# A change to a kernel

A Trainium2 kernel in Tile for eight cores. Each change is traced through the code before it is run; then its result is given, and at the end why.

## The inputs

From the reference program:

~~~python
kernel_name = 'mk_recurrent_d1_jaxref_r4_0cc78c'
_drawn_inputs = setup_float32
def setup_float32(seed: int=0):
    np.random.seed(seed)
    _w = jnp.asarray
    def _L0_attn_setup():
        import jax, jax.numpy as jnp
        import numpy as np
        B, S, D = (2, 512, 1024)
        NH, NKV = (32, 8)
        HD = D // NH
        NREP = NH // NKV
        SCALE = HD ** (-0.5)
        key = jax.random.key(0)
        kx, kq, kk, kv, ko = jax.random.split(key, 5)
        s = 0.02
        return {'x': jax.random.normal(kx, (B, S, D), dtype=jnp.float32), 'wq': jax.random.normal(kq, (D, NH * HD), dtype=jnp.float32) * s, 'wk': jax.random.normal(kk, (D, NKV * HD), dtype=jnp.float32) * s, 'wv': jax.random.normal(kv, (D, NKV * HD), dtype=jnp.float32) * s, 'wo': jax.random.normal(ko, (NH * HD, D), dtype=jnp.float32) * s}
    _L0_attn_in = _L0_attn_setup()
    def _L0_ffn_setup():
        import jax, jax.numpy as jnp
        import numpy as np
        B, S, D, O, E, R = (2, 1024, 1024, 1024, 8, 16)
        TOP_K = 2
        SCALING = 32.0 / 16.0
        key = jax.random.key(0)
        k = jax.random.split(key, 6)
        x = jax.random.normal(k[0], (B, S, D), dtype=jnp.float32)
        W_base = jax.random.normal(k[1], (O, D), dtype=jnp.float32) * 0.02
        b_base = jax.random.normal(k[2], (O,), dtype=jnp.float32) * 0.02
        W_router = jax.random.normal(k[3], (E, D), dtype=jnp.float32) * 0.01
        lora_A = jax.random.normal(k[4], (E, R, D), dtype=jnp.float32) * (1.0 / np.sqrt(D))
        lora_B = jax.random.normal(k[5], (E, O, R), dtype=jnp.float32) * 0.02
        return {'x': x, 'W_base': W_base, 'b_base': b_base, 'W_router': W_router, 'lora_A': lora_A, 'lora_B': lora_B}
    _L0_ffn_in = _L0_ffn_setup()
    _d = {'L0_attn_x': _L0_attn_in['x'], 'L0_attn_wq': _L0_attn_in['wq'], 'L0_attn_wk': _L0_attn_in['wk'], 'L0_attn_wv': _L0_attn_in['wv'], 'L0_attn_wo': _L0_attn_in['wo'], 'L0_ffn_W_base': _L0_ffn_in['W_base'], 'L0_ffn_b_base': _L0_ffn_in['b_base'], 'L0_ffn_W_router': _L0_ffn_in['W_router'], 'L0_ffn_lora_A': _L0_ffn_in['lora_A'], 'L0_ffn_lora_B': _L0_ffn_in['lora_B']}
    _x0 = _d['L0_attn_x']
    _d['L0_attn_x'] = jax.random.normal(jax.random.fold_in(jax.random.key(0), 1), (2, 2048, 1024), dtype=_x0.dtype)
    del _x0
    return _d
def setup_float32(seed=0):
    import zlib
    import numpy as np
    out = dict(_drawn_inputs(seed))
    spreads = {}
    factors = {'L0_attn_wq': 8.0,
     'L0_attn_wk': 8.0,
     'L0_attn_wv': 3.862,
     'L0_attn_wo': 3.914,
     'L0_ffn_W_base': 4.694,
     'L0_ffn_b_base': 25.433,
     'L0_ffn_W_router': 8.0,
     'L0_ffn_lora_A': 8.0,
     'L0_ffn_lora_B': 8.0}
    for name, (base, spread) in spreads.items():
        noise = np.random.default_rng([zlib.crc32(name.encode()), seed]).standard_normal(out[name].shape)
        drawn = base * np.exp(spread * noise) if base else spread * noise
        out[name] = jnp.asarray(drawn.astype(out[name].dtype))
    for name, factor in factors.items():
        out[name] = (out[name] * factor).astype(out[name].dtype)
    return out
def setup_inputs():
    return {k: jnp.asarray(v).astype(jnp.bfloat16) for k, v in setup_float32(0).items()}
~~~

## The kernel

This version passes the check below. Parts that the changes do not touch are left out, as marked.

~~~python
import concourse.bass as bass
import concourse.tile as tile
from concourse import mybir
BF = mybir.dt.bfloat16
F32 = mybir.dt.float32
U32 = mybir.dt.uint32
AF = mybir.ActivationFunctionType
ALU = mybir.AluOpType
AX = mybir.AxisListType
ALL = ("core_a", "core_b", "hbm")
GROUP = [list(range(8))]
SCALE = 32.0 ** -0.5
SHIFT = 70.0 / SCALE
NEG = -1.0e30
WARM = 2
LOW = 1.0e-30
LASTPM = 1.001
def input_shard_spec():
    return {
        "L0_attn_wq": (None, ALL),
        "L0_attn_wk": (None, ALL),
        "L0_attn_wv": (None, ALL),
        "L0_ffn_W_base": (ALL, None),
        "L0_ffn_b_base": (ALL,),
        "L0_ffn_lora_B": (None, ALL, None),
    }
def kernel(tc, ins, outs):
# ... lines 28 to 33 left out
    with ExitStack() as es:
        pool = lambda name, bufs: es.enter_context(tc.sbuf_pool(name=name, bufs=bufs))
        cst = pool("cst", 1)
        big = pool("big", 3)
        wk2 = pool("wk2", 2)
        ft = pool("ft", 5)
        sm = pool("sm", 2)
# ... lines 41 to 44 left out
        def T(p, shape, dt, name, tag=None):
            return p.tile(shape, dt, name=name, tag=tag or name)
        E = mybir.EngineType
# ... lines 48 to 50 left out
        def load_x(p):
            if p < 3:
                nc.sync.dma_start(out=xo[p][:], in_=x[bass.ds(row0 + p * 512, 128), :])
            else:
                for b in range(2):
                    nc.sync.dma_start(out=xo[p][64 * b:64 * b + 64, :], in_=x[bass.ds(pid * 64 + 2048 * b + 1536, 64), :])
        def halves_x():
            for b in range(2):
                for n in range(2):
                    nc.sync.dma_start(out=xo[3][64 * n:64 * n + 64, 512 * b:512 * b + 512], in_=x[bass.ds(pid * 64 + 2048 * b + 1536, 64), 512 * n:512 * n + 512])
# ... lines 61 to 65 left out
        nc.sync.dma_start(out=wq[:], in_=ins["L0_attn_wq"][:, :].rearrange("(k p) c -> p k c", p=128))
        wb_in = T(wk2, [128, 1024], BF, "wb_in", tag="yo")
        lb_in = T(cst, [128, 8, 16], BF, "lb_in")
        bcol = T(cst, [128, 1], BF, "bcol")
        la_in = T(wk2, [128, 1024], BF, "la_in", tag="yo")
        wr_in = T(ft, [8, 1024], BF, "wr_in", tag="f")
        def gate_load(t):
            nc.gpsimd.memset(t, 0.0)
        def base_loads():
            gate_load(wb_in[:, 0:1])
            nc.sync.dma_start(out=wb_in[:], in_=ins["L0_ffn_W_base"][:, :])
            nc.sync.dma_start(out=lb_in[:], in_=ins["L0_ffn_lora_B"][:, :, :].rearrange("e o r -> o e r"))
            nc.sync.dma_start(out=bcol[:], in_=ins["L0_ffn_b_base"][:].rearrange("(o a) -> o a", a=1))
        def lora_loads():
            gate_load(xo[2][:, 0:1])
            load_x(2)
            nc.sync.dma_start(out=la_in[:], in_=ins["L0_ffn_lora_A"][:, :, :].flatten_outer_dims())
            nc.sync.dma_start(out=wr_in[:], in_=ins["L0_ffn_W_router"][:, :])
            load_x(3)
        wo = T(cst, [128, 8, 1024], BF, "wo")
        def const(shape, dt, name, fill, *sels, eng=None):
            t = T(cst, shape, dt, name)
            (eng or nc.gpsimd).memset(t[:], fill)
            for pattern, cmp, v, base, cm, rows in sels:
                nc.gpsimd.affine_select(out=t[rows, :], in_=t[rows, :], pattern=pattern, compare_op=cmp, fill=v, base=base, channel_multiplier=cm)
            return t
        def zeros(shape, name, eng):
            t = T(cst, shape, BF, name)
            fl = t[:]
            if len(shape) == 3:
                fl = fl.rearrange("p a b -> p (a b)")
            eng.memset(fl.bitcast(U32), 0)
            return t
# ... lines 99 to 103 left out
        KT = [zeros([128, 4, 128], f"KT{b}", nc.vector) for b in range(2)]
        mbt = [zeros([128, 4, 128], f"mbt{b}", nc.vector) for b in range(2)]
        KA = [T(cst, [128, 2048], BF, f"KA{b}") for b in range(2)]
        for b in range(2):
            nc.gpsimd.memset(KA[b][:].bitcast(U32), 0x3F803F80)
        QA = [[None, None], [None, None]]
        V = [T(cst, [128, 16, 34], BF, f"V{b}") for b in range(2)]
        xT = [T(cst, [128, 9, 128], BF, f"xT{p}") for p in range(4)]
        RS = [T(cst, [128, 2], F32, f"RS{p}") for p in range(4)]
        VAL, VE, STT = {}, {}, {}
        def own_t(p, ks):
            if ks[0] == 0:
                PTR[p] = T(ps_s, [128, 8, 128], BF, "ptr", tag="pS")
            pt = PTR[p]
            for k in ks:
                nc.tensor.transpose(pt[:, k, :], xo[p][:, 128 * k:128 * k + 128], ident[:])
            nc.scalar.copy(xT[p][:, ks[0]:ks[-1] + 1, :], pt[:, ks[0]:ks[-1] + 1, :])
        PTR = {}
        def stat_half(p, h):
            if h == 0:
                STT[p] = T(sm, [128, 2, 6], F32, "st")
            nc.vector.bn_stats(STT[p][:, h, :], xo[p][:, 512 * h:512 * h + 512])
        def stat_pow(p):
            mv = T(sm, [128, 2], F32, "mv")
            nc.vector.bn_aggr(mv[:], STT[p][:])
            vals = T(cst, [128, 3], F32, f"vals{p}")
            ve = T(cst, [128, 1], F32, f"ve{p}")
            nc.vector.tensor_scalar(ve[:], mv[:, 1:2], 1e-5, None, op0=ALU.add)
            nc.gpsimd.tensor_tensor(vals[:, 1:2], ve[:], mhalf[:], op=ALU.pow)
            nc.vector.tensor_copy(vals[:, 0:1], mv[:, 0:1])
            nc.vector.tensor_copy(S9[p][:, 6:7], vals[:, 0:1])
            VAL[p], VE[p] = vals, ve
        def s9_step(p, n):
            vals, s9 = VAL[p], S9[p]
            if n == 0:
                nc.vector.tensor_tensor(vals[:, 2:3], VE[p][:], vals[:, 1:2], op=ALU.mult)
            elif n == 1:
                nc.vector.tensor_copy(s9[:, 0:3], vals[:])
            else:
                nc.vector.tensor_tensor(s9[:, 3:6], vals[:], s9[:, 0:3], op=ALU.subtract)
        def stat_rows(p, early=False):
            pt = T(ps_s, [128, 128], BF, "ptr1", tag="pS") if early else T(ps_m, [128, 128], BF, "ptr1", tag="m")
            nc.tensor.transpose(pt[:], S9[p][:], ident[:])
            return pt
        def stat_copy(p, pt):
            nc.vector.tensor_copy(xT[p][:, 8, :], pt[:])
        def stat_rs(p):
            nc.vector.tensor_copy(RS[p][:, 0:1], VAL[p][:, 1:2])
            nc.vector.tensor_scalar(RS[p][:, 1:2], VAL[p][:, 1:2], 0.5, None, op0=ALU.mult)
        def gather(*pairs, before=None, between=None, middle=None):
            with tc.collective(replica_groups=GROUP, shared_outs=[d[:] for d, _ in pairs], sems=len(pairs)) as cc:
# ... lines 155 to 158 left out
                for n, (dst, src) in enumerate(pairs):
                    incs.append(cc.remote_dma_broadcast_einops(dst[:].rearrange("p r k t -> p r (k t)"), src[:].rearrange("p k t -> p (k t)"), remote_sem=sems[n], repeat="R p f -> S p R f"))
                    if n == 0 and between is not None:
                        between()
                if middle is not None:
                    middle[0]()
                for n, (dst, src) in enumerate(pairs):
                    cc.wait_inc(sems[n], incs[n], acquire=[dst[:]])
                    if n == 0 and middle is not None:
                        middle[1]()
        xall = [T(big, [128, 8, 9, 128], BF, f"xa{p}", tag="big") for p in range(3)]
        C = {}
        w9 = T(cst, [128, 192], BF, "w9")
        wbT = T(cst, [128, 10, 128], BF, "wbT")
        def sum_columns(srcT, n, name):
            o9 = T(cst, [n, 128], BF, name)
            nc.vector.memset(o9[:].bitcast(U32), 0)
            pcs = T(ps_m, [n, 1], F32, "pcs", tag="m")
            for k in range(8):
                nc.tensor.matmul(pcs[:], srcT(k), onesq[:, 0:1], start=(k == 0), stop=(k == 7))
            cs = T(sm, [n, 1], F32, name + "s")
            nc.vector.tensor_scalar(cs[:], pcs[:], -1.0, None, op0=ALU.mult)
            nc.vector.tensor_copy(o9[:, 0:1], cs[:])
            nc.vector.tensor_copy(o9[:, 3:4], cs[:])
            nc.vector.tensor_tensor(o9[:, 6:7], cs[:], o9[:, 0:1], op=ALU.subtract)
            return o9
        def weight_sums():
            pc = T(ps_m, [128, 192], F32, "pc", tag="m")
            for k in range(8):
                nc.tensor.matmul(pc[:, 128:192], onesq[:], wkv[:, k, :], start=(k == 0), stop=(k == 7))
            for k in range(8):
                nc.tensor.matmul(pc[:, 0:128], onesq[:], wq[:, k, :], start=(k == 0), stop=(k == 7))
            return pc
        def weight_rows(pc):
            chi = T(cst, [128, 192], BF, "chi")
            nc.vector.tensor_copy(chi[:], pc[:])
            clo = T(cst, [128, 192], F32, "clo")
            nc.vector.tensor_tensor(clo[:], pc[:], chi[:], op=ALU.subtract)
            nc.vector.tensor_scalar(clo[:], clo[:], C["cB"][:], None, op0=ALU.mult)
            nc.vector.scalar_tensor_tensor(w9[:], chi[:], C["cA"][:], clo[:], op0=ALU.mult, op1=ALU.add)
        wball = T(cst, [128, 8, 10, 128], BF, "wball")
        laT = T(cst, [128, 9, 136], BF, "laT")
        PASS, LAT = 0.263, 0.22
        clk = {"pe": 0.0, "act": 0.0, "dve": 0.0}
        slots = [0.0, 0.0]
        INF = 1.0e9
        owner = [None]
        deferred = []
        def pe(us):
            clk["pe"] += us
        def dve(us, after=None):
            t = max(clk["dve"], clk["pe"] + LAT if after is None else after) + us
            clk["dve"] = t
            return t
        def act(us, after=None):
            t = max(clk["act"], clk["pe"] + LAT if after is None else after) + us
            clk["act"] = t
            return t
        def copy(out_, in_, act_us, dve_us, after=None):
            base = clk["pe"] + LAT if after is None else after
            if max(clk["act"], base) + act_us < max(clk["dve"], base) + dve_us:
                nc.scalar.copy(out_, in_)
                return act(act_us, after)
            nc.vector.tensor_copy(out_, in_)
            return dve(dve_us, after)
        def take():
            i = min((0, 1), key=lambda j: slots[j])
            slots[i] = INF
            return i
        def free(t, i):
            slots[i] = t + LAT
        def close():
            owner[0] = None
        QS, RB, KVS, QT, MT, KVT = {}, {}, {}, {}, {}, {}
        LATE = []
        def tok(p, b, k):
            return xall[p][:, :, k, 64 * b:64 * b + 64] if p == 3 else xall[p][:, 4 * b:4 * b + 4, k, :]
        def project_kv(p, pre=None):
# ... lines 237 to 267 left out
            for k in range(4 if pre is not None else 0, 9):
                for b in range(2):
                    nc.tensor.matmul(pkv[64 * b:64 * b + 64, :], wkv[:, k, :] if k < 8 else w9[:, 128:192], tok(p, b, k), start=(k == 0), stop=(k == 8))
                if k % 3 == 2 and k < 8 and pre is None:
                    yield 3, None, 0
            close()
            kvs = T(wk2, [128, 512], BF, "kvs")
            def spread_kt(b):
                kr = slice(64 * b, 64 * b + 32)
                for g in range(4):
                    nc.vector.tensor_copy(KT[b][32 * g:32 * g + 32, g, :], kvs[kr, 0:128])
                dve(0.4)
            def spread(b):
                kr = slice(64 * b, 64 * b + 32)
                nc.vector.tensor_copy(KA[b][0:32, c], kvs[kr, :])
                nc.vector.tensor_copy(KA[b][64:96, c], kvs[kr, :])
                dve(0.4)
            for b in range(2):
                r = slice(64 * b, 64 * b + 64)
                nc.vector.tensor_tensor(kvs[r, :], pkv[r, :], rb[b][r, :], op=ALU.mult)
                t = dve(0.6)
                if p == 0 and b == 0:
                    spread_kt(0)
            free(t, sl)
# ... lines 292 to 294 left out
            else:
                LATE.extend([lambda: spread(0), lambda: spread_kt(1), lambda: spread(1)])
            KVS[p], KVT[p] = kvs, t
        def project_v(p):
            yield 1, "small", KVT[p]
            sl = take()
            kvs = KVS[p]
            pv = T(ps_m, [128, 4, 4, 32], BF, "pvt", tag="m")
            for j in range(4):
                nc.tensor.transpose(pv[:, j, :, :].rearrange("t a d -> t (a d)"), kvs[:, 128 * j:128 * j + 128], ident[:])
            for bb in range(2):
                nc.vector.tensor_copy(V[bb][:, 4 * p:4 * p + 4, 0:32], pv[:, :, 2 * bb + 1, :])
            free(dve(0.3), sl)
        def project_q(p, b, pre=None):
# ... lines 309 to 316 left out
            for k in range(4 if pre is not None else 0, 9):
                nc.tensor.matmul(pq[:], wq[:, k, :] if k < 8 else w9[:, 0:128], tok(p, b, k), start=(k == 0), stop=(k == 8))
                if k % 3 == 2 and k < 8 and pre is None:
                    yield 3, None, 0
            close()
            qs = T(wk2, [128, 512], BF, f"qs{b}")
            nc.vector.tensor_tensor(qs[:], pq[:], RB[b, p][:], op=ALU.mult)
            t = dve(0.6)
            if sl is not None:
                free(t, sl)
            for h in range(4):
                if p == 0 and b == 1:
                    nc.gpsimd.tensor_copy(QA[b][h // 2][64 * (h % 2):64 * (h % 2) + 32, c], qs[32 * h:32 * h + 32, :])
                elif p < 3:
# ... lines 331 to 336 left out
        def standin(p, b):
            qs = QS[b, p]
            c = slice(512 * p, 512 * p + 512)
            mx = T(sm, [128, 4, 4], F32, "mx")
            first = p == 0 and b == 0
            if first:
                sa = T(ps_s, [128, 1024], F32, "psxa", tag="pS")
            groups = [(0,), (1,), (2, 3)] if p == 0 else [(0, 1), (2, 3)]
            todo = []
            for grp in groups:
                small = not first or grp[0] == 2
                yield 1, "small" if small else None, QT[b, p]
                sl = take() if small else None
                diag = p == 0 and grp[0] == 0
                nk = 128 if diag else 64
                n = len(grp) * 4 * nk
                if not small:
                    ps = sa[:, 512 * grp[0]:512 * grp[0] + n]
                else:
                    ps = T(ps_m, [128, n], F32, "psx", tag="m")[:]
                ps = ps.rearrange("p (a h k) -> p a h k", h=4, k=nk)
                for j, i in enumerate(grp):
                    nc.tensor.matmul(ps[:, j], qs[:, 128 * i:128 * i + 128], KT[b][:, :, 0:nk], start=True, stop=True)
                def reduce(grp=grp, ps=ps, diag=diag, sl=sl):
                    if diag:
                        tmp = T(ft, [128, 4, 128], F32, "tmpm", tag="f")
                        nc.vector.tensor_tensor(tmp[:], ps[:, 0], cmask[:].rearrange("p (o q) -> p o q", o=1).to_broadcast([128, 4, 128]), op=ALU.add)
                        nc.vector.tensor_reduce(mx[:, 0, :], tmp[:], axis=AX.X, op=ALU.max)
                        dve(0.6)
                    else:
                        nc.vector.tensor_reduce(mx[:, grp[0]:grp[0] + len(grp), :], ps, axis=AX.X, op=ALU.max)
                    t = dve(0.6)
                    if sl is not None:
                        free(t, sl)
                if first:
                    todo.append(reduce)
                else:
                    reduce()
            for fn in todo:
                fn()
            yield from shift_rows(p, b, mx, SHIFT)
        def shift_rows(p, b, mx, shift):
# ... lines 379 to 389 left out
            for h in range(4):
                r = 64 * (h % 2) + 32
                if p == 0 and h % 2:
                    nc.scalar.copy(QA[b][h // 2][r:r + 1, c], pm[32 * h:32 * h + 1, :])
                else:
                    nc.vector.tensor_copy(QA[b][h // 2][r:r + 1, c], pm[32 * h:32 * h + 1, :])
            t = dve(1.35)
            free(t, sl)
            MT[p, b] = t + LAT
        def exact_rows(p, b):
            mx = T(sm, [128, 4, 4], F32, "mx")
# ... lines 401 to 420 left out
        PT = {}
        def units_of(p, b):
            us = []
            for kb in range(4 * p):
                for pr in range(2):
                    us.append([(kb, pr, 0, 0)])
            d = 4 * p
            us += [[(d, pr, 0, 0)] for pr in range(2)]
            us += [[(d + 3, pr, 384, 0), (d + 1, pr, 128, 128)] for pr in range(2)]
            us += [[(d + 2, 0, 256, 0), (d + 2, 1, 256, 256)]]
            return us
        def scores(p, b, unit):
            pS = T(ps_s, [128, 2, 512], F32, "pS")
            P = T(ptp, [128, 2, 512], BF, "P")
            diag = []
            for kb, pr, off, at in unit:
                n = 512 - off
                mask = p == 0 and kb == 0
                for g in range(2):
                    r = slice(64 * g, 64 * g + 64)
                    nc.tensor.matmul(pS[:, g, at:at + n], KA[b][r, 128 * kb:128 * kb + 128], QA[b][pr][r, 512 * p + off:512 * p + 512], start=True, stop=not mask, tile_position=(64 * g, 0))
                if mask:
                    for g in range(2):
                        r = slice(64 * g, 64 * g + 64)
                        nc.tensor.matmul(pS[:, g, 0:128], MA[r, :], MB[r, :], start=False, stop=True, tile_position=(64 * g, 0))
                if kb >= 4 * p:
                    diag.append(at)
                for g in range(2):
                    PT[p, b, kb, 2 * pr + g] = (P, g, at - off)
            nc.scalar.activation(P[:], pS[:], AF.Exp, scale=SCALE)
            if not diag:
                return None
            def clamp():
                n = len(diag)
                st = diag[1] - diag[0] if n == 2 else 128
                v = P[:].rearrange("p g (c q) -> p g c q", q=st)[:, :, 0:n, 0:128]
                nc.vector.tensor_tensor(v, v, dmask[:].rearrange("p (a c q) -> p a c q", a=1, c=1).to_broadcast([128, 2, n, 128]), op=ALU.min)
            return clamp
        def values(p, b, unit):
            if unit[0][0] == 0 and unit[0][1] == 0:
                if b == 0:
                    if p < 3:
                        attT[p] = T(wk2, [128, 2, 512], BF, "attT")
                    else:
                        attT[p] = T(wk2, [128, 2, 8, 66], BF, "attT3", tag="attT")
                        nc.vector.memset(attT[p][:, :, :, 64:66], 0.0)
                acc[0] = T(ps_o, [128, 2, 4, 33], F32, "po")
                acc[1] = T(ps_o, [128, 2, 4, 33], F32, "pl")
                for t in range(2):
                    nc.tensor.matmul(acc[t][:].rearrange("p i h d -> p (i h d)"), zero[:], wq[:].rearrange("p k c -> p (k c)")[:, 0:264], start=True, stop=False)
            d = 4 * p
            for kb, pr, off, at in unit:
                for i in range(off // 128, 4):
                    for h in (2 * pr, 2 * pr + 1):
                        P, g, sh = PT[p, b, kb, h]
                        c = sh + 128 * i
                        nc.tensor.matmul(acc[i // 2][:, i % 2, h, :], P[:, g, c:c + 128], V[b][:, kb, 0:33], start=False, stop=(h == 3 and ((kb == d + 1 and i == 1) or (kb == d + 2 and i == 3))))
        AT = {}
        def normalise(p, b, parts):
            if (p, b) not in AT:
                AT[p, b] = (T(wk2, [128, 4, 4, 32], BF, "at"), T(sm, [128, 4, 4, 1], F32, "rl"))
            at, rl = AT[p, b]
            for i in parts:
                sl = slice(2 * i, 2 * i + 2)
                nc.vector.reciprocal(rl[:, sl], acc[i][:, :, :, 32:33])
                nc.vector.tensor_tensor(at[:, sl], acc[i][:, :, :, 0:32], rl[:, sl].to_broadcast([128, 2, 4, 32]), op=ALU.mult)
        def to_features(p, b, t, parts):
            yield 0.5 * len(parts), "small", t
            sl = take()
            at, rl = AT[p, b]
            c = slice(256 * parts[0], 256 * parts[-1] + 256)
            pa = T(ps_m, [128, 256 * len(parts)], BF, "pa", tag="m")
            for i in range(2 * len(parts)):
                nc.tensor.transpose(pa[:, 128 * i:128 * i + 128], at[:, 2 * parts[0] + i, :, :].rearrange("p h d -> p (h d)"), ident[:])
            last = (p, b) == (3, 1) and parts[-1] == 1 and not exact
            def running_min():
                nc.vector.tensor_tensor(flag[:], flag[:], rl[:].rearrange("p a b c -> p (a b c)"), op=ALU.min)
            if last:
                running_min()
                low = T(sm, [128, 1], F32, "low")
                nc.vector.tensor_reduce(low[:], flag[:], axis=AX.X, op=ALU.min)
                nc.vector.tensor_scalar(attT[p][:, b, :, 64], low[:].to_broadcast([128, 8]), LOW, None, op0=ALU.is_lt)
            if p < 3:
                nc.vector.tensor_copy(attT[p][:, b, c], pa[:])
            else:
                nc.vector.tensor_copy(attT[p][:, b, 4 * parts[0]:4 * parts[-1] + 4, 0:64], pa[:].rearrange("p (r t) -> p r t", t=64))
            free(dve(0.35), sl)
            if parts[-1] == 1:
                if p == 3:
                    exchange_half(b)
                elif b == 1:
                    exchange(p)
                if not last and not exact:
                    running_min()
        exact = []
        G = [T(cst, [128, 1024], BF, f"G{p}") for p in range(4)]
        def gate(p, wait):
            yield 2.5, "small", wait
            sl = take()
            pr_ = T(ps_m, [128, 136], F32, "prt", tag="m")
            for k in range(9):
                nc.tensor.matmul(pr_[:], xT[p][:, k, :], laT[:, k, :], start=(k == 0), stop=(k == 8))
            lg = T(sm, [128, 8], F32, "lg")
            nc.vector.tensor_scalar(lg[:], pr_[:, 128:136], RS[p][:, 0:1], None, op0=ALU.mult)
            m8 = T(sm, [128, 8], F32, "m8")
            i8 = T(sm, [128, 8], U32, "i8")
            nc.vector.max_with_indices(m8[:], i8[:], lg[:])
            d = T(sm, [128, 1], F32, "d")
            nc.vector.tensor_tensor(d[:], m8[:, 0:1], m8[:, 1:2], op=ALU.subtract)
            t = dve(0.6)
            fi = T(sm, [128, 2], F32, "fi")
            nc.vector.tensor_copy(fi[:], i8[:, 0:2])
            e1 = T(sm, [128, 8], F32, "e1")
            nc.vector.tensor_scalar(e1[:], iota8[:], fi[:, 0:1], None, op0=ALU.is_equal)
            e2 = T(sm, [128, 8], F32, "e2")
            nc.vector.tensor_scalar(e2[:], iota8[:], fi[:, 1:2], None, op0=ALU.is_equal)
            dve(0.3)
            th = T(sm, [128, 1], F32, "th")
            nc.scalar.activation(th[:], d[:], AF.Tanh, scale=0.5)
            yield 0, None, act(0.25, t) + LAT
            w1 = T(sm, [128, 2], F32, "w1")
            nc.vector.tensor_scalar(w1[:, 0:1], th[:], 1.0, None, op0=ALU.add)
            nc.vector.tensor_scalar(w1[:, 1:2], th[:], -1.0, 1.0, op0=ALU.mult, op1=ALU.add)
            nc.vector.tensor_scalar(e1[:], e1[:], w1[:, 0:1], None, op0=ALU.mult)
            wt = T(sm, [128, 8], F32, "wt")
            nc.vector.scalar_tensor_tensor(wt[:], e2[:], w1[:, 1:2], e1[:], op0=ALU.mult, op1=ALU.add)
            hw = T(sm, [128, 8, 16], BF, "hw")
            nc.vector.tensor_tensor(hw[:], pr_[:, 0:128].rearrange("p (e r) -> p e r", e=8), wt[:].rearrange("p (e o) -> p e o", o=1).to_broadcast([128, 8, 16]), op=ALU.mult)
            t = dve(0.5)
            free(t, sl)
            yield 0.3, "small", t + LAT
            sl = take()
            hT = T(sm, [128, 128], BF, "hT")
            pth = T(ps_m, [128, 128], BF, "pth", tag="m")
            nc.tensor.transpose(pth[:], hw[:].rearrange("p e r -> p (e r)"), ident[:])
            nc.vector.tensor_copy(hT[:], pth[:])
            th_ = dve(0.15) + LAT
            free(th_, sl)
            if p == 3:
                for b in range(2):
                    for n in range(2):
                        nc.vector.tensor_copy(RSB[b][64 * n:64 * n + 64, :], RS[3][64 * b:64 * b + 64, :])
                halves_x()
                dve(0.3)
            for n in range(2):
                yield 3, "acc", 0
                sl = take()
                pf = T(ps_m, [128, 512], F32, "pf", tag="m")
                def add(w, k, **flags):
                    if p == 3:
                        for m in range(2):
                            nc.tensor.matmul(pf[64 * m:64 * m + 64, :], w[:, 64 * n:64 * n + 64], wball[:, 4 * m:4 * m + 4, k, :], **flags)
                    else:
                        nc.tensor.matmul(pf[:], w, wball[:, 4 * n:4 * n + 4, k, :], **flags)
                for k in range(8):
                    add(xT[p][:, k, :], k, start=(k == 0), stop=False)
                    if k == 2:
                        yield 3, None, 0
                    if k == 5:
                        yield 4, None, th_
                add(xT[p][:, 8, :], 9, start=False, stop=False)
                add(hT[:], 8, start=False, stop=True)
                close()
                tt = T(ft, [128, 512], F32, "tt", tag="f")
                nc.scalar.activation(tt[:], pf[:], AF.Tanh, scale=(RSB[n] if p == 3 else RS[p])[:, 1:2])
                yield 0, None, act(0.49) + LAT
                nc.vector.scalar_tensor_tensor(G[p][:, 512 * n:512 * n + 512], tt[:], 1.0, pf[:], op0=ALU.add, op1=ALU.mult)
                free(dve(0.6), sl)
            gated.add(p)
        gated, wo_loaded, lora_done = set(), [], []
        RSB = [T(cst, [128, 2], F32, f"RSB{b}") for b in range(2)]
        AR = {}
        def exchange(p):
            ar = T(wk2, [128, 8, 128], BF, "ar")
            AR[p] = ar
            with tc.collective(replica_groups=GROUP, shared_outs=[ar[:]], sems=1) as cc:
                (s,) = cc.sems
                inc = cc.remote_dma_broadcast_einops(ar[:], attT[p][:].rearrange("p b (j t) -> p (b j) t", t=128), remote_sem=s, rearrange="R p S f -> S p R f")
                cc.wait_inc(s, inc, acquire=[ar[:]])
        def exchange_half(b):
            ar = T(wk2, [128, 8, 66], BF, "arh", tag="ar")
            AR[3, b] = ar
            with tc.collective(replica_groups=GROUP, shared_outs=[ar[:]], sems=1) as cc:
                (s,) = cc.sems
                inc = cc.remote_dma_broadcast_einops(ar[:], attT[3][:, b], remote_sem=s, rearrange="R p S f -> S p R f")
                cc.wait_inc(s, inc, acquire=[ar[:]])
        def finish_half(b):
            ar = AR[3, b]
            yo = T(wk2, [128, 512], BF, "yoh", tag="yo")
            yield 3, "acc", XT[3, b]
            sl = take()
            pp = T(ps_m, [128, 512], F32, "pp", tag="m")
            for k in range(8):
                for n in range(2):
                    nc.tensor.matmul(pp[64 * n:64 * n + 64, :], ar[:, k, 0:64], wo[:, k, 512 * n:512 * n + 512], start=(k == 0), stop=(k == 7))
                if k % 3 == 2:
                    yield (3 if k == 2 else 2), None, 0
            close()
            parts = 2 if b == 1 else 1
            w = 512 // parts
            oa = [T(big, [128, 8, w], BF, f"oah{b}", tag="big") for _ in range(parts)]
            with tc.collective(replica_groups=GROUP, shared_outs=[o[:] for o in oa], sems=parts) as cc:
                incs = []
                for m in range(parts):
                    c = slice(512 * b + w * m, 512 * b + w * m + w)
                    v = slice(w * m, w * m + w)
                    y = T(ft, [128, w], F32, "y", tag="f")
                    nc.vector.scalar_tensor_tensor(y[:], pp[:, v], RSB[b][:, 0:1], G[3][:, c], op0=ALU.mult, op1=ALU.mult)
                    free(dve(0.6 / parts), sl)
                    nc.vector.tensor_tensor(yo[:, v], y[:], xo[3][:, c], op=ALU.add)
                    dve(0.6 / parts)
                    incs.append(cc.remote_dma_broadcast_einops(oa[m][:], yo[:, v], remote_sem=cc.sems[m], repeat="R p f -> S p R f"))
                for m in range(parts):
                    cc.wait_inc(cc.sems[m], incs[m], acquire=[oa[m][:]])
            for m in range(parts):
                for n in range(2):
                    nc.sync.dma_start(out=out[b, 1536:2048, 512 * n + w * m:512 * n + w * m + w].rearrange("(r t) o -> t r o", t=64), in_=oa[m][64 * n:64 * n + 64, :, :])
        def finish(p):
            ar = AR[p]
            yo = T(wk2, [128, 1024], BF, "yo")
            for n in range(2):
                cols = slice(512 * n, 512 * n + 512)
                yield 3, "acc", XT[p]
                sl = take()
                pp = T(ps_m, [128, 512], F32, "pp", tag="m")
                for k in range(8):
                    nc.tensor.matmul(pp[:], ar[:, k, :], wo[:, k, cols], start=(k == 0), stop=(k == 7))
                    if k % 3 == 2:
                        yield (3 if k == 2 else 2), None, 0
                close()
                y = T(ft, [128, 512], F32, "y", tag="f")
                nc.vector.scalar_tensor_tensor(y[:], pp[:], RS[p][:, 0:1], G[p][:, cols], op0=ALU.mult, op1=ALU.mult)
                free(dve(0.6), sl)
                nc.vector.tensor_tensor(yo[:, cols], y[:], xo[p][:, cols], op=ALU.add)
                dve(0.6)
            oa = T(big, [128, 8, 1024], BF, f"oa{p}", tag="big")
            with tc.collective(replica_groups=GROUP, shared_outs=[oa[:]], sems=1) as cc:
                (s,) = cc.sems
                inc = cc.remote_dma_broadcast_einops(oa[:], yo[:], remote_sem=s, repeat="R p f -> S p R f")
                cc.wait_inc(s, inc, acquire=[oa[:]])
            for b in range(2):
                nc.sync.dma_start(out=out[b, 512 * p:512 * p + 512, :].rearrange("(j t) o -> t j o", t=128), in_=oa[:, 4 * b:4 * b + 4, :])
        def load_wo():
            yield 0, None, 0
            nc.vector.tensor_copy(wo[:, 0, 0:1], QS[0, 1][:, 0:1])
            dve(0.07)
            nc.sync.dma_start(out=wo[:], in_=ins["L0_attn_wo"][:, :].rearrange("(k p) c -> p k c", p=128))
            wo_loaded.append(1)
        def lora_weights():
            yield 2, "small", 13.5
            sl = take()
            pt = T(ps_m, [128, 8, 128], BF, "ptr", tag="m")
            for k in range(8):
                nc.tensor.transpose(pt[:, k, :], la_in[:, 128 * k:128 * k + 128], ident[:])
            nc.vector.tensor_copy(laT[:, 0:8, 0:128], pt[:])
            free(dve(0.6), sl)
            yield 1, "small", 0
            sl = take()
            pt = T(ps_m, [128, 8, 8], BF, "ptr8", tag="m")
            for k in range(8):
                nc.tensor.transpose(pt[:, k, :], wr_in[:, 128 * k:128 * k + 128], ident[0:8, 0:8])
            nc.vector.tensor_copy(laT[:, 0:8, 128:136], pt[:])
            free(dve(0.1), sl)
            yield 1, "small", clk["dve"] + LAT
            sl = take()
            la9 = sum_columns(lambda k: laT[:, k, 0:128], 128, "la9")
            free(dve(0.2), sl)
            dve(0.6)
            yield 1, "small", 0
            sl = take()
            wr9 = sum_columns(lambda k: laT[:, k, 128:136], 8, "wr9")
            free(dve(0.2), sl)
            t = dve(0.6)
            yield 1, "small", t + LAT
            sl = take()
            pt = T(ps_m, [128, 136], BF, "ptr3", tag="m")
            nc.tensor.transpose(pt[:, 0:128], la9[:], ident[:])
            nc.tensor.transpose(pt[:, 128:136], wr9[:], ident[0:8, 0:8])
            nc.vector.tensor_copy(laT[:, 8, :], pt[:])
            free(dve(0.15), sl)
            lora_done.append(1)
        def run(*gens):
            for g in gens:
                for _ in g:
                    pass
        def base_weights():
            yield 2, None, 7.0
            pt = T(ps_s, [128, 8, 128], BF, "ptr", tag="pS")
            for k in range(8):
                nc.tensor.transpose(pt[:, k, :], wb_in[:, 128 * k:128 * k + 128], ident[:])
            nc.scalar.copy(wbT[:, 0:8, :], pt[:])
            act(0.904)
            yield 0.5, "small", clk["act"] + LAT
            sl = take()
            o9 = sum_columns(lambda k: wbT[:, k, :], 128, "wb9")
            free(dve(0.2), sl)
            t = dve(0.4)
            nc.vector.tensor_copy(o9[:, 2:3], bcol[:])
            nc.vector.tensor_copy(o9[:, 5:6], bcol[:])
            t = dve(0.15)
            yield 0.5, "small", t + LAT
            sl = take()
            pt = T(ps_m, [128, 2, 128], BF, "ptr2", tag="m")
            nc.tensor.transpose(pt[:, 0, :], lb_in[:].rearrange("o e r -> o (e r)"), ident[:])
            nc.tensor.transpose(pt[:, 1, :], o9[:], ident[:])
            nc.vector.tensor_copy(wbT[:, 8:10, :], pt[:])
            free(dve(0.2), sl)
            gather((wball, wbT))
            WT.append(max(clk["pe"] + 2.0, GT[1]) + 7.3)
        def own_piece(p):
            yield 2, "small", 15.0
            sl = take()
            pt = T(ps_m, [128, 8, 128], BF, "ptr", tag="m")
            for k in range(8):
                nc.tensor.transpose(pt[:, k, :], xo[p][:, 128 * k:128 * k + 128], ident[:])
            free(copy(xT[p][:, 0:8, :], pt[:], 0.904, 1.13), sl)
            stat_half(p, 0)
            dve(0.6, 0)
            yield 0, None, 0
            stat_half(p, 1)
            stat_pow(p)
            t = dve(1.0, 0) + 0.7
            yield 0, None, t
            for n in range(3):
                s9_step(p, n)
            stat_rs(p)
            t = dve(0.7)
            yield 0.3, "small", t + LAT
            sl = take()
            stat_copy(p, stat_rows(p))
            free(dve(0.13), sl)
            gather((xall[p], xT[p]))
            gathered.add(p)
            GT[p] = max(clk["pe"] + 2.0, WT[0] if p == 2 else GT[2]) + (7.0 if p == 3 else 7.5)
        def last_piece():
            xall.append(T(big, [128, 8, 9, 128], BF, "xa3", tag="big"))
            yield from own_piece(3)
        def pieces(t, ks):
            return t[:, :, ks.start:ks.stop, :].rearrange("p r k t -> p r (k t)")
        def send(cc, n, dst, src, ks):
            return cc.remote_dma_broadcast_einops(pieces(dst, ks), src[:, ks.start:ks.stop, :].rearrange("p k t -> p (k t)"), remote_sem=cc.sems[n], repeat="R p f -> S p R f")
        LO, HI, ALLK = range(0, 4), range(4, 9), range(0, 9)
        with tc.collective(replica_groups=GROUP, shared_outs=[xall[0][:], xall[1][:]], sems=3) as cc:
            own_t(0, range(0, 4))
            stat_half(0, 0)
            stat_half(0, 1)
# ... lines 767 to 802 left out
            for n in range(3):
                s9_step(1, n)
            stat_copy(1, stat_rows(1, early=True))
            stat_rs(1)
            inc2 = send(cc, 2, xall[1], xT[1], ALLK)
            lora_loads()
            QA[0][1] = zeros([128, 2048], "QA01", nc.gpsimd)
            C["cmask"] = const([128, 128], F32, "cmask", 0.0, ([[-1, 128]], ALU.is_ge, NEG, 0, 1, full))
            for b in range(2):
                nc.gpsimd.memset(V[b][:, :, 32:34], 2.0)
            for pr in range(2):
                QA[1][pr] = zeros([128, 2048], f"QA1{pr}", nc.gpsimd)
            g0, g1 = slice(0, 64), slice(64, 128)
            C["MA"] = const([128, 128], BF, "MA", 1.0, *[([[1, 128]], ALU.is_ge, 0.0, -1, -2, g) for g in (g0, g1)])
            C["MB"] = const([128, 128], BF, "MB", -30000.0, *[([[-1, 128]], ALU.is_ge, 0.0, 0, 2, g) for g in (g0, g1)])
            C["dmask"] = const([128, 128], BF, "dmask", 3.0e38, ([[1, 128]], ALU.is_ge, 0.0, 0, -1, full))
            C["zero"] = const([128, 128], BF, "zero", 0.0)
            C["flag"] = const([128, 16], F32, "flag", 1.0)
            C["iota8"] = T(cst, [128, 8], F32, "iota8")
            nc.gpsimd.iota(C["iota8"][:], pattern=[[1, 8]], base=0, channel_multiplier=0, allow_small_or_imprecise_dtypes=True)
            cc.wait_inc(cc.sems[1], inc1, acquire=[pieces(xall[0], HI)])
            cc.wait_inc(cc.sems[2], inc2, acquire=[xall[1][:]])
        sel, cA, cB, cmask, MA, MB, dmask, zero, flag, iota8 = (C[n] for n in ("sel", "cA", "cB", "cmask", "MA", "MB", "dmask", "zero", "flag", "iota8"))
        prologue.close()
        main = ExitStack()
        main.enter_context(tc.manual_schedule(engines={E.PE, E.Activation, E.DVE, E.Pool}))
        flag, iota8 = C["flag"], C["iota8"]
        GT, XT, WT = {0: 0.0, 1: 11.0, 2: INF, 3: INF}, {}, []
        gathered = {1}
        units = [(p, b, u) for p in range(4) for b in range(2) for u in units_of(p, b)]
        N = len(units)
        start = {}
        for i, (p, b, u) in enumerate(units):
            start.setdefault((p, b), i)
        class Stream:
            def __init__(self, loose):
                self.loose = loose
                self.items = []
                self.cur = None
                self.next = None
            def add(self, when, make, need=None):
                self.items.append((when, make, need))
            def head(self, i):
                while self.cur is None and self.items:
                    able = [n for n, (when, make, need) in enumerate(self.items) if i >= when and (need is None or need())]
                    if not able or (able[0] and not self.loose):
                        return None
                    self.cur = self.items.pop(able[0])[1]()
                    self.next = next(self.cur, None)
                    if self.next is None:
                        self.cur = None
                return self.next if self.cur is not None else None
            def step(self):
                pe(self.next[0] * PASS)
                self.next = next(self.cur, None)
                if self.next is None:
                    self.cur = None
        ST = {n: Stream(n == "B") for n in "NSLAB"}
        def start_time(n, i):
            h = ST[n].head(i)
            if h is None:
                return INF
            if h[1] == "acc" and owner[0] not in (None, n):
                return INF
            t = h[2]
            if h[1] is not None:
                t = max(t, min(slots))
            return t
        def do(n):
            h = ST[n].next
            if h[1] == "acc":
                owner[0] = n
            ST[n].step()
        exp_done, pv_ready, clamps = {}, {}, []
        pvq = []
        state = {"i": 0, "norm": 0.0, "passes": 0.0}
        def run_clamps(force=None):
            while clamps and (clamps[0][1] <= clk["pe"] + 0.1 or (force is not None and clamps[0][0] <= force)):
                j, t, fn = clamps.pop(0)
                fn()
                pv_ready[j] = dve(0.33, t) + LAT
        def do_scores(n):
            for _ in range(n):
                i = state["i"]
                p, b, u = units[i]
                for j in (i - 2,):
                    if j in exp_done:
                        clk["pe"] = max(clk["pe"], exp_done[j] + 0.1)
                fn = scores(p, b, u)
                pe(0.263 + (0.109 if _ == 0 else 0))
                exp_done[i] = act(0.904)
                pv_ready[i] = exp_done[i] + LAT
                if fn is not None:
                    clamps.append((i, exp_done[i] + LAT, fn))
                    pv_ready[i] = INF
                pvq.append(i)
                state["i"] += 1
            pe(0.109)
        def scores_time():
            i = state["i"]
            if i >= N or len(pvq) > 4:
                return INF
            t = 0.0
            for j in (i, min(i + 1, N - 1)):
                p, b, u = units[j]
                if (p, b) not in MT:
                    return INF
                t = max(t, MT[p, b])
            if i >= 2:
                t = max(t, exp_done[i - 2], exp_done[i - 1] - 0.45)
            return t
        def do_pv():
            j = pvq.pop(0)
            run_clamps(j)
            p, b, u = units[j]
            values(p, b, u)
            pe(0.2)
            early = (p, b) == (3, 1)
            if early and u[0][0] == 4 * p + 3 and u[0][1] == 1:
                run_clamps(N)
                normalise(p, b, (0,))
                t = dve(0.5) + LAT
                ST["N"].add(0, lambda: to_features(p, b, t, (0,)))
            if u[0][0] == 4 * p + 2:
                parts = (1,) if early else (0, 1)
                normalise(p, b, parts)
                t = dve(0.5 * len(parts)) + LAT
                state["norm"] = t
                ST["N"].add(0, lambda: to_features(p, b, t, parts))
                XT[(p, b) if p == 3 else p] = t + 6.0
        def pv_time():
            if not pvq:
                return INF
            j = pvq[0]
            if j != state["i"] - 1 or True:
                t = pv_ready[j]
            p, b, u = units[j]
            if t >= INF:
                t = exp_done[j] + 0.7
            if u[0][0] == 0 and u[0][1] == 0:
                t = max(t, state["norm"])
            return t
        def keep_warm(n):
            warm = T(ps_m, [128, 512], F32, "warm", tag="m")
            for _ in range(n):
                nc.tensor.matmul(warm[:], ident[:], KA[0][:, 0:512], start=True, stop=True)
            pe(n * PASS)
        S = ST["S"]
        def drive(gen, last=False):
            for passes, kind, ready in gen:
                if last and passes == LASTPM:
                    return ready
                clk["pe"] = max(clk["pe"], ready, min(slots) if kind else 0.0)
                pe(passes * PASS)
        clk["pe"] = 3.6
        drive(project_kv(0, early["kv"]))
        drive(project_q(0, 0, early[0]))
        drive(project_q(0, 1, early[1]))
        first_standin = standin(0, 0)
        ready = drive(first_standin, last=True)
        L = ST["L"]
        L.cur = base_weights()
        L.next = next(L.cur)
        L.step()
        S.cur, S.next = first_standin, (LASTPM, "small", ready)
        ST["A"].add(0, lambda: project_v(0))
        S.add(0, lambda: standin(0, 1))
        for p in range(1, 4):
            w = start[p - 1, 0]
            ST["A"].add(w, lambda p=p: project_kv(p), lambda p=p: p in gathered)
            ST["A"].add(w, lambda p=p: project_v(p))
            for b in range(2):
                ST["A"].add(w, lambda p=p, b=b: project_q(p, b))
                S.add(w, lambda p=p, b=b: standin(p, b), lambda p=p, b=b: (b, p) in QS)
        B = ST["B"]
        ST["L"].add(0, lambda: own_piece(2), lambda: (0, 1) in MT)
        ST["L"].add(0, last_piece, lambda: (1, 0) in MT)
        GATE_AT = (0, 21, 50, 78)
        FINISH_AT = (10, 89, 85)
        B.add(0, lambda: finish_half(0), lambda: (3, 0) in AR and 3 in gated)
        for p in (2, 1, 0):
            B.add(FINISH_AT[p], lambda p=p: finish(p), lambda p=p: p in AR and p in gated and wo_loaded)
        B.add(0, lora_weights, lambda: (0, 1) in MT)
        B.add(0, load_wo, lambda: (0, 1) in QS and WT)
        for p in range(4):
            B.add(GATE_AT[p], lambda p=p: gate(p, WT[0]), lambda p=p: WT and lora_done)
        PACE = {0: 4.70, 1: 1.59, 2: 1.77, 3: 1.92}
        CAP = 4.78
        passes = 0.0
        target = 0.0
        while state["i"] < N or pvq or any(ST[n].head(N) is not None or ST[n].items for n in "NSLAB"):
            i = state["i"]
            now = clk["pe"]
            run_clamps()
            ts = scores_time()
            tv = pv_time()
            tf = {n: start_time(n, i) for n in "NSLAB"}
            lim = now + 0.02
            pick = None
            paced = passes >= target or i >= N
            if ts <= lim and paced:
                pick = "scores"
            elif len(pvq) > 3 and tv <= lim:
                pick = "pv"
            else:
                for n in "NLSAB":
                    if tf[n] <= lim:
                        pick = n
                        break
                if pick is None and tv <= lim:
                    pick = "pv"
                if pick is None:
                    cand = [(tv + 0.01, "pv"), (ts, "scores")] + [(tf[n], n) for n in "NSLAB"]
                    t, pick = min(cand)
                    assert t < INF, (i, N, pvq, tf, slots, owner)
                    clk["pe"] = max(now, t)
            if pick == "scores":
                n = 2 if i + 1 < N else 1
                target += n * PACE[units[i][0]]
                passes = max(passes, target - CAP)
                do_scores(n)
                if i >= N - 9:
                    keep_warm(2)
            elif pick == "pv":
                do_pv()
            else:
                passes += ST[pick].next[0]
                do(pick)
        keep_warm(6)
        run(finish_half(1))
        fs = T(sm, [128, 1], F32, "fs")
        nc.vector.tensor_reduce(fs[:], AR[3, 1][:, :, 64], axis=AX.X, op=ALU.add)
        fb = T(sm, [128, 1], BF, "fb")
        nc.vector.tensor_copy(fb[:], fs[:])
        pn = T(ps_m, [1, 1], F32, "pn", tag="m")
        nc.tensor.matmul(pn[:], fb[:], onesq[:, 0:1], start=True, stop=True)
        count = T(sm, [1, 1], mybir.dt.int32, "count")
        nc.vector.tensor_copy(count[:], pn[:])
        main.close()
        flagged = nc.values_load(count[0:1, 0:1], min_val=0, max_val=1024)
        with tc.If(flagged > 0):
            exact.append(1)
            for d in (AR, AT, PT):
                d.clear()
            for p in range(4):
                for b in range(2):
                    run(exact_rows(p, b))
                    for u in units_of(p, b):
                        clamp = scores(p, b, u)
                        if clamp is not None:
                            clamp()
                        values(p, b, u)
                    normalise(p, b, (0, 1))
                    run(to_features(p, b, 0.0, (0, 1)))
                    if p == 3:
                        run(finish_half(b))
                if p < 3:
                    run(finish(p))
~~~

## The check

Each version is built for the chip and then run in the instruction-level simulator with its race detector on. The run must end, and the outputs must be finite and agree with the reference within bounds. A version can fail by a data race, a semaphore race, a deadlock, NaN or inf, wrong values, a read of memory that it has not written, or a refusal by the build. The simulator fills memory that was never written with NaN and refuses most reads of bytes that still belong to an earlier tile. Tile gives a tile its slot at its first write; tiles of one tag take their slots in the order in which the code first writes them, while other ready work may be reordered; a deadlock over slots is found when the kernel is built. The race detector takes semaphore waits and drains, with what follows from them, as order. Queue order serves between TensorE's matmuls and transposes, except in the row-tile case below; on another engine it does not order a compute instruction's write after an earlier compute instruction's read, whatever the distance. It also counts as data races, when nothing orders them, two engines on one PSUM bank and 32-partition quadrant, reads included; two matmuls from different row tiles of one tiling mode into one bank and quadrant; and two Pool instructions in which different Q7 cores both read or both write the same 16 partitions, the cores being counted from each operand's start partition. A wait on an engine's compute instruction covers its earlier compute instructions. Most reads of SBUF or PSUM bytes last written under another tensor's name are refused, padding included.

## Change 1, to the kernel above

~~~diff
--- before.py
+++ after.py
@@ -965,7 +965,7 @@
         L.next = next(L.cur)
         L.step()
         S.cur, S.next = first_standin, (LASTPM, "small", ready)
-        ST["A"].add(0, lambda: project_v(0))
+        ST["A"].add(0, lambda: project_v(0), lambda: (0, 0) in MT)
         S.add(0, lambda: standin(0, 1))
         for p in range(1, 4):
             w = start[p - 1, 0]
@@ -977,17 +977,17 @@
         B = ST["B"]
         ST["L"].add(0, lambda: own_piece(2), lambda: (0, 1) in MT)
         ST["L"].add(0, last_piece, lambda: (1, 0) in MT)
-        GATE_AT = (0, 21, 50, 78)
-        FINISH_AT = (10, 89, 85)
+        GATE_AT = (0, 21, 50, 98)
+        FINISH_AT = (0, 133, 136)
         B.add(0, lambda: finish_half(0), lambda: (3, 0) in AR and 3 in gated)
         for p in (2, 1, 0):
-            B.add(FINISH_AT[p], lambda p=p: finish(p), lambda p=p: p in AR and p in gated and wo_loaded)
+            B.add(FINISH_AT[p], lambda p=p: finish(p), lambda p=p: p in AR and p in gated and wo_loaded and 3 in gathered)
         B.add(0, lora_weights, lambda: (0, 1) in MT)
         B.add(0, load_wo, lambda: (0, 1) in QS and WT)
         for p in range(4):
             B.add(GATE_AT[p], lambda p=p: gate(p, WT[0]), lambda p=p: WT and lora_done)
-        PACE = {0: 4.70, 1: 1.59, 2: 1.77, 3: 1.92}
-        CAP = 4.78
+        PACE = {0: 4.52, 1: 0.00, 2: 1.77, 3: 2.24}
+        CAP = 3.96
         passes = 0.0
         target = 0.0
         while state["i"] < N or pvq or any(ST[n].head(N) is not None or ST[n].items for n in "NSLAB"):
~~~

### Trace

1. Hunk by hunk.
 - `project_v(0)` gains the need `(0, 0) in MT`: its place moves (tag "m", V[0], V[1]).
 - GATE_AT[3] goes 78→98 (xT[3], xo[3], RSB, G[3]).
 - FINISH_AT (10, 89, 85)→(0, 133, 136), which moves the reads of AR[p] (tag "ar"), "yo" and "big".
 - `finish(p)` gains `3 in gathered`.
 - PACE and CAP alter emission order. No shape, index or semaphore count changes.

2. Unit numbers. `units_of` gives 8p+5 units, so starts are 0, 5, 10, 23, 36, 57, 78, 107 and N = 136. FINISH_AT[2] = 136 is still reachable: `i >= when` holds at i = 136, and the loop runs while any stream has items.

3. `project_v(0)` delayed: can `values(0,0)` read V before its write? Scores need MT for units i and i+1. Stream A holds project_v(0) at its front, non-loose, so kv(1) and q(1,*) follow it. MT[0,0] comes from the shift_rows of `first_standin`, which depends on QS and KT, not V. After that A outranks an unready pv, and the emission order is a matter of the clocks. If values came first it would be a read of V columns 0:32 before any write; in the picker, "NLSAB" is tested before pv except with `len(pvq) > 3`, and pv waits for exp and clamp. project_v(0), one small step, is then available as soon as MT[0,0] exists. This closes on the printed picker.

4. Gate 3 at 98. `halves_x()` overwrites xo[3], which own_piece(3) reads. Scores of unit 78 need MT[3,0], hence project_kv(3), hence `3 in gathered`, so the piece was emitted long before 98. Closed.

5. Tag "big", bufs 3: xa0, xa1, xa2, then xa3 in xa0's slot. With `3 in gathered`, oa0 comes after xa3 and takes xa1's slot, freed by the piece 1 projections. oah0, oa1 and oa2 follow over xa2, xa3 and oa0, all of which are read by then. No cycle there.

6. Tag "ar", pool `wk2 = pool("wk2", 2)`: two slots. Writers in code order: `exchange(0)`, `exchange(1)`, `exchange(2)` (name "ar"), then `T(wk2, [128, 8, 66], BF, "arh", tag="ar")` for b = 0 and b = 1. Each slot is released by the matmuls `ar[:, k, :]` in finish(p), or `ar[:, k, 0:64]` in finish_half.
 - ar0 and ar1 fill both slots; ar2 takes ar0's slot after finish(0).
 - exchange_half(0) is emitted soon after unit 107, when (3,0) is normalised. It needs the slot of ar1 or ar2.
 - Formerly finish(2) and finish(1) were able from 85 and 89 and stood before gate(3) in the list. Now finish(1) is able only from i = 133 and finish(2) from 136.

7. Question: is finish_half(0) emitted before finish(1)? Stream B is loose and takes the first able item; `finish_half(0)` is first in the list, with need `(3, 0) in AR and 3 in gated`. AR[3,0] is set when exchange_half(0) is emitted, about i = 109. gate(3) is able from 98. If gate(3) ends before i = 133, B takes finish_half(0) ahead of finish(1).

8. Count of passes. A gate is about 2.5+0.3+20 = 23, finish 16, lora 6, and projections with stand-ins about 36 per piece, part of them in left-out lines. All fillers except finish(1), finish(2) and finish_half(0) come to about 240. Targets to 133 give 10·4.52 + 42·1.77 + 55·2.24 ≈ 242, plus what fits into piece 1, where PACE is 0 but scores still wait on ACT's 0.904 per unit. So gate(3) should end some units before 133, though the margin is moderate. Stream A's projections must be finished by 78, which leaves mainly B after that.

9. Consequence. PE is inside `tc.manual_schedule`, so its order is the code's. finish_half(0)'s matmuls wait for arh0; arh0's broadcast waits for a slot of ar1 or ar2; their last readers are finish(1) and finish(2), later in PE order. That is a cycle on every core. If gate(3) instead started at or after 133, finish(1) would go first and the cycle would not form.

10. Remaining places. Tag "yo": each yo is sent within its finish, so two slots serve. Tag "m" under `keep_warm`: at i ≥ 127 B holds at most one slot and to_features frees its own in the step, so a slot remains. attT3 takes attT1's slot, sent by exchange(1).

11. Forecast: the cycle over the two "ar" slots is met at build if gate(3) finishes before unit 133, which the pass count favours; nothing else found fails.

Verdict before the run: it deadlocks (chance of passing: 36 in 100).

### Result

The version deadlocked.

~~~text
concourse.bass_interp.DeadlockException: Deadlock detected!
Tile arh_2957 (needed by I-2958, InstRemoteDMABroadcastHostgenTriggerAnt from kernel.py::603) is waiting for a slot of tag 'ar' of pool 'wk2' (bufs=2); all of that tag's slots are held by ar_1602, ar_2426.
If the tiles on a line above must be live at the same time, raise bufs= for their tag or give some of them another tag.
Core 0, ins I-2959, InstRegisterAlu from kernel.py::603 deadlocked waiting for instruction I-2958, InstRemoteDMABroadcastHostgenTriggerAnt from kernel.py::603 to start in instruction I-2959
Core 0, ins I-2960, InstRemoteDMABroadcastHostgenTriggerAnt from kernel.py::605 deadlocked waiting for instruction I-2958, InstRemoteDMABroadcastHostgenTriggerAnt from kernel.py::603 to complete in instruction I-2960
Core 0, ins I-2960, InstRemoteDMABroadcastHostgenTriggerAnt from kernel.py::605 deadlocked waiting for instruction I-2959, InstRegisterAlu from kernel.py::603 to start in instruction I-2960
Core 0, ins I-2961, InstRemoteWaitInc from kernel.py::606 deadlocked waiting for instruction I-2960, InstRemoteDMABroadcastHostgenTriggerAnt from kernel.py::605 to complete in instruction I-2961
Core 0, ins I-2961, InstRemoteWaitInc from kernel.py::606 deadlocked waiting for instruction I-2958, InstRemoteDMABroadcastHostgenTriggerAnt from kernel.py::603 to start in instruction I-2961
Core 0, ins I-3043, InstMatmult from kernel.py::615 deadlocked waiting for instruction I-2961, InstRemoteWaitInc from kernel.py::606 to complete in instruction I-3043
Core 0, ins I-3044, InstMatmult from kernel.py::615 deadlocked waiting for instruction I-2961, InstRemoteWaitInc from kernel.py::606 to complete in instruction I-3044
Core 0, ins I-3044, InstMatmult from kernel.py::615 deadlocked waiting for instruction I-3043, InstMatmult from kernel.py::615 to start in instruction I-3044
[cut]
~~~

## Trying a fix

Steps 7 and 9 found it. arh_2957 at line 603 is the tile of `exchange_half(0)`; ar_1602 and ar_2426 are AR[1] and AR[2]. Matmul I-3043 at line 615 is in `finish_half(0)`, ahead of the reads in `finish(1)` and `finish(2)`. The message is cut. One must precede it.

~~~diff
--- before.py
+++ after.py
@@ -589,4 +589,5 @@
             gated.add(p)
         gated, wo_loaded, lora_done = set(), [], []
+        finished = set()
         RSB = [T(cst, [128, 2], F32, f"RSB{b}") for b in range(2)]
         AR = {}
@@ -661,4 +662,5 @@
             for b in range(2):
                 nc.sync.dma_start(out=out[b, 512 * p:512 * p + 512, :].rearrange("(j t) o -> t j o", t=128), in_=oa[:, 4 * b:4 * b + 4, :])
+            finished.add(p)
         def load_wo():
             yield 0, None, 0
@@ -980,5 +982,5 @@
         GATE_AT = (0, 21, 50, 98)
         FINISH_AT = (0, 133, 136)
-        B.add(0, lambda: finish_half(0), lambda: (3, 0) in AR and 3 in gated)
+        B.add(0, lambda: finish_half(0), lambda: (3, 0) in AR and 3 in gated and 1 in finished)
         for p in (2, 1, 0):
             B.add(FINISH_AT[p], lambda p=p: finish(p), lambda p=p: p in AR and p in gated and wo_loaded and 3 in gathered)
~~~

`finish(1)` is able from unit 133 and waits for nothing of piece 3's attention, so AR[1] is released before `finish_half(0)` reads arh0. arh1 then takes the slot of AR[2] or arh0, both read before the closing `finish_half(1)`. No tile is added. The risks are the crowded tail over tags "yo" and "big", where no cycle was found, and a race that the deadlock hid, such as the later `project_v(0)`. Chance of passing: 82 in 100.

The patched version passed the check.

The run confirms that with one slot of tag "ar" freed first, the build ends and the check passes; the patched version was not run on a chip. The patch cures the fault. It gives up the early place of `finish_half(0)`, which now waits for all of `finish(1)` to be emitted, at unit 133 or later. The hunks of change 1 are shown good only together and with this patch.

## Why change 1 failed

The rule, from tag "ar" with `bufs=2`: a slot passes on only after its tile's last reader, so where `tc.manual_schedule` fixes TensorE's order and that reader is on TensorE, it must stand in that order ahead of work that needs the tile which takes this slot. The `wait_inc` holds no engine; the matmul waits because it reads the acquired `ar`. Before the change, 85 and 89 made `finish(2)` and `finish(1)` able well before (3,0) ends at unit 106.

On a chip. The build stops while the instructions are being ordered, so no program exists and nothing reaches a chip.

The trace in hindsight. Steps 6, 7 and 9 decided it: two slots, `finish_half(0)` first in the list, and `finish(1)` held to 133 and `finish(2)` to 136.

Step 8 is false where it says "Stream A's projections must be finished by 78": `project_q(3, 1)` is needed only when unit 106 is emitted, because `scores_time` asks for MT of units 106 and 107. Its other sums recount: 45.2 + 74.34 + 123.2 = 242.74, a gate 22.8, a finish 16, lora 6.

The 36 passes per piece rested in part on left-out lines and were an estimate. The result settles the open doubt of step 8: stream B took `gate(3)` before `finish(1)` became able. The condition in steps 7 and 11, that `gate(3)` ends before 133, is sufficient for the cycle but not necessary: B runs one item at a time, so a `gate(3)` begun before 133 and ended later would still be followed by `finish_half(0)`, the first in the list. The patched version removes that dependence on the clocks: `1 in finished` puts `finish(1)` first in either case.

Step 6 is incomplete in two points that do not touch the verdict: `AR[3, 1]` is also read by the `tensor_reduce` after `finish_half(1)`, and the `tc.If` arm writes tag "ar" again. The patched version passed, so no second fault showed, and the doubt about the later `project_v(0)` did not come true.

To carry over. When a change delays the consumers of tiles in a tag with few slots, list that tag's writers in order and check that each writer's slot is freed by readers issued before the engine work that waits on that writer.
